# A change to a kernel

A Trainium2 kernel in raw Bass. Each change is traced through the code before it is run; then its result is given, and at the end why.

## The inputs

From the reference program:

~~~python
kernel_name = 'mk_perceiver_d1_seqx_r2_171e0f'
~~~

The reference program's inputs, by name, type and shape:

~~~text
x: float32 [16, 64, 512]
ctx_1024: float32 [16, 1601, 512]
L0_xattn_Wq: float32 [512, 512]
L0_xattn_Wk: float32 [512, 512]
L0_xattn_Wv: float32 [512, 512]
L0_xattn_Wp: float32 [512, 512]
L0_xattn_bp: float32 [512]
L0_attn_Wq: float32 [512, 512]
L0_attn_bq: float32 [512]
L0_attn_Wk: float32 [512, 512]
L0_attn_bk: float32 [512]
L0_attn_Wv: float32 [512, 512]
L0_attn_bv: float32 [512]
L0_attn_Wo: float32 [512, 512]
L0_attn_bo: float32 [512]
L0_ffn_W_fc: float32 [2048, 512]
L0_ffn_W_proj: float32 [512, 2048]
~~~

## The kernel

This version passes the check below. Parts that the changes do not touch are left out, as marked.

~~~python
import numpy as np
import concourse.bass as bass
from concourse import mybir
from contextlib import ExitStack
F32 = mybir.dt.float32
F32R = mybir.dt.float32r
ALU = mybir.AluOpType
ACT = mybir.ActivationFunctionType
AX = mybir.AxisListType
B, N, M, D = 16, 64, 1601, 512
H, DH = 16, 32
FF = 2048
P = 128
DC = D // P
MP = M + M % 2
TOK = B * N
TT = TOK // P
JT = -(-M // P)
JL = M - (JT - 1) * P
MK = JT * P
KW = 402
KC = -(-MP // KW)
KWL = MP - (KC - 1) * KW
NBLK = H * DH // P
HB = P // DH
HQ = HB * N
HALF_T = JT // 2
RING = 3
SCALE = float(DH) ** -0.5
EPS = 1e-5
STORED = (B - 1) * N
VT = JT - 1
LEFT = JL * B
# ... lines 34 to 39 left out
ACT_N = KEYS + VT // 2
DVE_N = VT - VT // 2
TREE_N = 7
# ... lines 43 to 49 stand in the diff
    return P if t < JT - 1 else JL
def ltile(j):
    return min(P, LEFT - j * P)
# ... lines 53 to 78 left out
def three_passes(pe, out, left, right):
    for c in range(DC):
        for n, (a, b) in enumerate(((0, 0), (1, 0), (0, 1))):
            mm = pe.matmul(out, left(a, c), right(b, c),
                           start=(c == 0 and n == 0), stop=(c == DC - 1 and n == 2))
    return mm
# ... lines 85 to 88 left out
TILES = KW // P
BY_QUARTER = [q * KW for q in range(-(-TT // TILES))]
TILES_LEFT = TT - TILES * (len(BY_QUARTER) - 1)
def tiles_of(q):
    return TILES if q < len(BY_QUARTER) - 1 else TILES_LEFT
class Context:
    def __init__(self, nc, ctx):
        self.raw = ctx.enter_context(nc.sbuf_tensor("y_raw", [P, DC * MP], F32))
        self.parts = ctx.enter_context(nc.sbuf_tensor("y_parts", [P, 2, DC, MP], F32R))
        self.keep = ctx.enter_context(nc.sbuf_tensor("w_keep", [P, 2, DC, D], F32R))
        raw = self.raw
        parts = self.parts[:].rearrange("p s c m -> p s (c m)")
        self.rows = raw[:, 0:DC * TOK]
        self.w_raw = raw[:, DC * TOK:DC * TOK + DC * D].rearrange("p (c e) -> p c e", c=DC)
        self.att = parts[:, :, 0:DC * TOK].rearrange("p s (c t) -> p s c t", c=DC)
        side = BY_QUARTER[-1] + TILES_LEFT * P
        assert side + D <= MP and 2 * D <= side
        self.w_side = [self.parts[:, :, :, at:at + D] for at in (side, 0, D)]
    def outputs(self, s, q):
        return self.parts[:, s, :, BY_QUARTER[q]:BY_QUARTER[q] + tiles_of(q) * P]
    def attended(self, s, c, t):
        at = BY_QUARTER[t // TILES] + t % TILES * P
        return self.parts[:, s, c, at:at + P]
# ... lines 112 to 117 left out
class Shared:
    def __init__(self, nc, ctx, context):
        sb = lambda n, s, d=F32: ctx.enter_context(nc.sbuf_tensor(n, s, d))
        sem = lambda n: ctx.enter_context(nc.semaphore(n))
        self.wk_s, self.wv_s = context.keep, sb("wv_s", [P, 2, DC, D], F32R)
        self.k_sb = sb("k_sb", [P, 2, MK])
        self.context = context
        self.y_in = [sem(f"y_in{q}") for q in range(KC)]
        self.y_hi_ok, self.y_lo_ok = sem("y_hi_ok"), sem("y_lo_ok")
        self.q_out = sem("q_out")
def prologue(nc, x, yT, wq, wk, q_dram, sh, ident, ones, s_ps):
    ctx = ExitStack()
    with ctx:
        sb = lambda n, s, d=F32: ctx.enter_context(nc.sbuf_tensor(n, s, d))
        sem = lambda n: ctx.enter_context(nc.semaphore(n))
        HALF = TT // 2
        HT = HALF * P
        NQ = NBLK * 2
        PAIR = 2
        y = sh.context
        xs = sb("p_x", [P, TT, D])
        xnT = sb("p_xnT", [P, 2, DC, TOK], F32R)
# ... lines 140 to 146 left out
        x_in = [sem(f"p_x_in{n}") for n in range(TT // PAIR)]
# ... lines 148 to 155 left out
        def _(sp):
            def rows(n):
                at = slice(n * PAIR * P, (n + 1) * PAIR * P)
                sp.dma_start(xs[:, n * PAIR:(n + 1) * PAIR], x[at].rearrange("(t p) d -> p t d", p=P)).then_inc(x_in[n], 16)
# ... lines 160 to 165 left out
            for q in range(KC):
                at, w = kchunk(q)
                sp.dma_start(y.raw[:, DC * at:DC * (at + w)], yT[0, :, DC * at:DC * (at + w)]).then_inc(sh.y_in[q], 16)
            for n in range(NQ):
                half, i = half_of(n)
                sp.wait_ge(q_ok, n + 1)
                sp.dma_start(q_dram[:, i, half * HT:(half + 1) * HT], xs[:, n]).then_inc(sh.q_out, 16)
        @block.gpsimd
        def _(pool):
            pool.memset(ident[:], 0.0).then_inc(ident_ok, 1)
# ... lines 176 to 181 left out
        def _(dve):
            def norm(half):
# ... lines 184 to 186 left out
                for t in tiles:
                    if t % PAIR == 0:
                        dve.wait_ge(x_in[t // PAIR], 16)
# ... lines 190 to 196 left out
                dve.wait_ge(root_ok, half + 1)
# ... lines 198 to 203 left out
                dve.tensor_scalar(ve[:, 3, at], ve[:, 4, at], -0.5, 1.5, ALU.mult, ALU.add).then_inc(ln_step, 1)
# ... lines 205 to 210 left out
            def low(half):
                for t in range(half * HALF, (half + 1) * HALF):
                    dve.wait_ge(xt_hi, t + 1)
                    at = slice(t * P, (t + 1) * P)
                    dve.tensor_tensor(xnT[:, 1, :, at], t_ps[t % 4][:].rearrange("p (c q) -> p c q", c=DC),
                                      xnT[:, 0, :, at].bitcast(F32), ALU.subtract).then_inc(xt_lo, 1)
            def context_low(q):
                dve.wait_ge(sh.y_hi_ok, q + 1)
                dve.tensor_tensor(y.part(1, q), y.quarter(q), y.part(0, q).bitcast(F32),
                                  ALU.subtract).then_inc(sh.y_lo_ok, 1)
# ... lines 221 to 231 left out
        def _(act):
            def root(half):
                at = slice(half * HALF, (half + 1) * HALF)
                act.wait_ge(var_ok, half + 1)
                act.activation(ve[:, 1, at], ve[:, 0, at], ACT.Sqrt).then_inc(root_ok, 1)
            def high(half):
                for t in range(half * HALF, (half + 1) * HALF):
                    act.wait_ge(turned, t + 1)
                    act.activation(xnT[:, 0, :, t * P:(t + 1) * P],
# ... lines 241 to 244 left out
            def context_high(q):
                act.wait_ge(sh.y_in[q], 16)
                act.activation(y.part(0, q), y.quarter(q), ACT.Copy).then_inc(sh.y_hi_ok, 1)
# ... lines 248 to 253 left out
            act.activation(sh.wk_s[:, 0], wk_raw[:], ACT.Copy).then_inc(wk_hi, 1)
# ... lines 255 to 265 left out
        def _(pe):
            def turn(half):
                for t in range(half * HALF, (half + 1) * HALF):
# ... lines 269 to 271 left out
                    for c in range(DC):
                        mm = pe.transpose(t_ps[t % 4][:, c * P:(c + 1) * P], xs[:, t, c * P:(c + 1) * P], ident[:])
                    mm.then_inc(turned, 1)
            def product(n, c, a, b, start=False, stop=False):
                half, i = half_of(n)
                return pe.matmul(q_bank[n % 4], wq_s[:, a, c, i * P:(i + 1) * P],
                                 xnT[:, b, c, half * HT:(half + 1) * HT], start=start, stop=stop)
            def first_queries(units):
                pe.wait_ge(wq_hi, 1)
                pe.wait_ge(xt_hi, HALF)
                for n in units:
                    for c in range(DC):
                        product(n, c, 0, 0, start=(c == 0))
                pe.wait_ge(wq_lo, 1)
                for n in units:
                    for c in range(DC):
                        product(n, c, 1, 0)
                pe.wait_ge(xt_lo, HALF)
                for n in units:
                    for c in range(DC):
                        mm = product(n, c, 0, 1, stop=(c == DC - 1))
                    mm.then_inc(q_ps, 1)
            def queries(units):
                for n in units:
                    half, i = half_of(n)
                    pe.wait_ge(xt_lo, HALF * (half + 1))
                    if n >= 4:
                        pe.wait_ge(q_ok, n - 3)
                    three_passes(pe, q_bank[n % 4], lambda a, c: wq_s[:, a, c, i * P:(i + 1) * P],
                                 lambda a, c: xnT[:, a, c, half * HT:(half + 1) * HT]).then_inc(q_ps, 1)
            pe.wait_ge(ident_ok, 2)
            turn(0)
# ... lines 304 to 310 stand in the diff
        sem = lambda n: ctx.enter_context(nc.semaphore(n))
        y, k_sb = sh.context, sh.k_sb
        y_in, y_hi_ok, y_lo_ok = sh.y_in, sh.y_hi_ok, sh.y_lo_ok
        v_sb = sb("v_sb", [P, JT, D])
        q_sb = sb("q_sb", [P, NBLK, N])
        with ExitStack() as first:
            first.enter_context(nc.sbuf_tensor("first_blocks", [P, NBLK - 1, JT, HQ], F32))
            left_parts = first.enter_context(nc.sbuf_tensor("left_parts", [P, LEFT_SLOTS, 2, DC, P], F32R))
# ... lines 319 to 324 left out
        ring = [ctx.enter_context(nc.psum_tensor(f"ring{i}", [P, 512], F32)) for i in range(RING)]
        small_ps = ctx.enter_context(nc.psum_tensor("small_ps", [P, 512], F32))
# ... lines 327 to 334 left out
        wp_lo, out_lo, x_in = sem("wp_lo"), sem("out_lo"), sem("x_early")
# ... lines 336 to 341 left out
        o_raw = y.rows.rearrange("p (c t) -> p c t", c=DC)
        block = ctx.enter_context(nc.Block())
        def bank(unit):
            return ring[place(unit) % RING]
        def left_bank(j):
            return ring[(KEYS + j) % RING]
        def left_raw(j):
            return left_rows[:, j, :].rearrange("p (c m) -> p c m", c=DC)
        def last_bank(i):
            return ring[i] if i < RING else small_ps
# ... lines 352 to 354 left out
        def row(n):
            a, b = PIECES[n]
            return peak_rows[:].unsqueeze(1).broadcast_to((P, b - a, HQ))
        def stored(q):
            return slice(q * TILES * P, min(q * TILES * P + tiles_of(q) * P, STORED))
# ... lines 360 to 366 left out
        def _(sp):
            def load(batch, q):
                at, w = kchunk(q)
                sp.dma_start(y.raw[:, DC * at:DC * (at + w)],
                             yT[bass.ds(batch, 1), :, DC * at:DC * (at + w)].rearrange("a p m -> (a p) m")
                             ).then_inc(y_in[q], 16)
            def load_q(batch):
                sp.dma_start(q_sb[:], q_dram[:, :, bass.ds(batch * N, N)]).then_inc(q_in, 16)
            def store(batch):
                sp.wait_ge(o_out, NBLK * (batch + 1))
                sp.dma_start(o_dram[:, :, bass.ds(batch * N, N)], o_sb[:]).then_inc(o_stored, 16)
            def load_left(batch):
                sp.dma_start(v_sb[0:JL, VT, :], v_left[bass.ds(batch * JL, JL), :]).then_inc(v_in, 16)
            def store_left(j):
                m = ltile(j)
                sp.wait_ge(*((left_act, j // 2 + 1) if j % 2 else (left_dve, j // 2 + 1)))
                sp.dma_start(v_left[j * P:j * P + m, :], left_rows[0:m, j, :]).then_inc(left_stored, 16)
# ... lines 384 to 396 left out
            sp.dma_start(wv_raw, wv.rearrange("(c p) e -> p c e", p=P)).then_inc(wv_in, 16)
            sp.wait_ge(sh.q_out, 16 * 2 * NBLK)
            load_q(0)
            sp.dma_start(left_rows, y_left).then_inc(left_in, 16)
# ... lines 401 to 404 left out
            sp.dma_start(y.w_raw, wp.rearrange("(c p) e -> p c e", p=P)).then_inc(wp_in, 16)
            sp.wait_ge(o_stored, 16 * (B - 1))
            for q in range(len(BY_QUARTER)):
# ... lines 408 to 415 stand in the diff
                done, at = len(PIECES) * (NBLK * b + i), SUMS * (NBLK * b + i)
                acc = fold[:, i, :]
                pool.wait_ge(turn_ok, NBLK * b + i + 1)
                pool.wait_ge(exp_ok, done + 1)
                pool.tensor_tensor(acc, prob[:, i, 0, :], prob[:, i, 1, :], ALU.add).then_inc(sum_step, 1)
                for t in range(2, JT):
                    if t in (PIECES[1][0], PIECES[2][0]):
                        pool.wait_ge(exp_ok, done + 2 + (t == PIECES[2][0]))
                    pool.wait_ge(sum_step, at + t - 1)
                    m = jtile(t)
                    pool.tensor_tensor(acc[0:m], acc[0:m], prob[0:m, i, t, :], ALU.add).then_inc(sum_step, 1)
# ... lines 427 to 432 stand in the diff
                if c == 0:
                    reached(act, s_full, 2 * NBLK * b + 2 * i - 2)
                at, w = kchunk(c)
# ... lines 436 to 453 left out
            def score(b, i, h):
# ... lines 455 to 458 left out
                act.activation(prob[:, i, a:z, :].rearrange("p t (g q) -> p t g q", g=HB),
                               s_ps[:, :, 0:(z - a) * N].rearrange("p g (t q) -> p t g q", q=N),
# ... lines 461 to 471 left out
            def gather(q):
                act.wait_ge(o_back[q], 16)
                act.wait_ge(full, UNITS * (B - 1) + KEYS + LAST_V[q] + 1)
                act.activation(stored_part(0, q), o_raw[:, :, stored(q)], ACT.Copy).then_inc(out_hi, 1)
            def value_weights():
                act.wait_ge(wv_in, 16)
                act.activation(sh.wv_s[:, 0], wv_raw, ACT.Copy).then_inc(wv_hi, 1)
# ... lines 479 to 506 left out
            def values_phase(b, more):
# ... lines 508 to 517 left out
                else:
                    act.wait_ge(wp_in, 16)
                    act.activation(y.keep[:, 0], y.w_raw, ACT.Copy).then_inc(wp_hi, 1)
# ... lines 521 to 550 left out
        def _(dve):
# ... lines 552 to 566 left out
            def wide(i):
                return fold[:, i::NBLK - i, :]
            def largest(b, i, h):
                at = TREE_N * (NBLK * b + i)
                if h == 0:
                    reached(dve, pv_ok, NBLK * b + i + 1 - NBLK)
                    dve.wait_ge(s_out, 2 * NBLK * b + 2 * i + 1)
                    dve.tensor_tensor(wide(i), prob[:, i, 0:2, :], prob[:, i, 2:4, :], ALU.max).then_inc(tree, 1)
                    dve.wait_ge(tree, at + 1)
                    dve.tensor_tensor(wide(i), wide(i), prob[:, i, 4:6, :], ALU.max).then_inc(tree, 1)
                    return
                dve.wait_ge(s_out, 2 * NBLK * b + 2 * i + 2)
                for n, t in enumerate((6, 8, 10)):
                    dve.wait_ge(tree, at + 2 + n)
                    dve.tensor_tensor(wide(i), wide(i), prob[:, i, t:t + 2, :], ALU.max).then_inc(tree, 1)
# ... lines 582 to 591 left out
            def subtract(b, i):
                dve.wait_ge(row_ok, NBLK * b + i + 1)
                for n in range(len(PIECES)):
                    dve.tensor_tensor(piece(i, n), piece(i, n), row(n), ALU.subtract).then_inc(sub_ok, 1)
# ... lines 596 to 603 left out
            def gather(q):
                dve.wait_ge(out_hi, q + 1)
                dve.tensor_tensor(stored_part(1, q), o_raw[:, :, stored(q)], stored_part(0, q).bitcast(F32),
                                  ALU.subtract).then_inc(out_lo, 1)
# ... lines 608 to 611 left out
            def keys_phase(b, past):
                if past:
                    output(b - 1, 0)
                else:
                    dve.wait_ge(wv_hi, 1)
                    dve.tensor_tensor(sh.wv_s[:, 1], wv_raw, sh.wv_s[:, 0].bitcast(F32),
# ... lines 618 to 622 left out
                for i in (1, 2):
# ... lines 624 to 629 left out
                    elif i == 1:
# ... lines 631 to 638 left out
            def values_phase(b, more):
# ... lines 640 to 652 left out
                if more:
                    low(b + 1, 1)
                else:
# ... lines 656 to 666 stand in the diff
                    gather(1)
            keys_phase(0, False)
            values_phase(0, True)
# ... lines 670 to 675 left out
            gather(2)
# ... lines 677 to 682 left out
        def _(pe):
            def emptied(b, unit):
# ... lines 685 to 689 left out
                elif u >= KEYS:
# ... lines 691 to 693 left out
            def keys(b, i, c):
# ... lines 695 to 699 left out
                three_passes(pe, bank(unit)[:, 0:w], lambda s, d: sh.wk_s[:, s, d, i * P:(i + 1) * P],
                             lambda s, d: y.parts[:, s, d, at:at + w]).then_inc(full, 1)
            def values(b, t):
                emptied(b, KEYS + t)
                three_passes(pe, bank(KEYS + t)[:], lambda s, d: y.parts[:, s, d, t * P:(t + 1) * P],
                             lambda s, d: sh.wv_s[:, s, d, :]).then_inc(full, 1)
            def left_emptied(j):
                pe.wait_ge(*((left_act, j // 2 + 1) if j % 2 else (left_dve, j // 2 + 1)))
            def left_values(j):
# ... lines 709 to 714 left out
                three_passes(pe, left_bank(j)[0:m, :], lambda s, d: left_parts[:, j % LEFT_SLOTS, s, d, 0:m],
                             lambda s, d: sh.wv_s[:, s, d, :]).then_inc(left_full, 1)
            def scores(b, i, h):
# ... lines 718 to 723 left out
                for t in range(a, z):
                    for g in range(HB):
                        rows = slice(g * DH, (g + 1) * DH)
                        for side in range(2):
                            at = t * P + side * N
                            mm = pe.matmul(s_ps[side * N:(side + 1) * N, g, (t - a) * N:(t - a + 1) * N],
                                           k_sb[rows, i % 2, at:at + N], q_sb[rows, i, :], start=True, stop=True)
                mm.then_inc(s_full, 1)
            def turn(b, i):
# ... lines 733 to 745 left out
            def weigh(b, i, at=small_ps):
# ... lines 747 to 758 left out
                for g in range(HB):
                    mm = pe.matmul(at[g * DH:(g + 1) * DH, N:2 * N], ones[:, 0:DH], fold[:, i, g * N:(g + 1) * N],
                                   start=True, stop=True)
                mm.then_inc(pv_ok, 1)
            def batch(b, past):
# ... lines 764 to 779 left out
                for i in (2, 3):
# ... lines 781 to 785 left out
                    turn(b, i - 2)
# ... lines 787 to 802 left out
                if past:
                    small_output(b - 1, 3)
                    turn(b, 2)
# ... lines 806 to 808 left out
                if not past:
                    small_rows(b, 1)
                    turn(b, 2)
# ... lines 812 to 816 left out
                small_rows(b, 2)
                turn(b, 3)
                values(b, 6)
# ... lines 820 to 830 stand in the diff
            batch(B - 1, True)
# ... lines 832 to 844 stand in the diff
        self.product, self.turn = product, turn
        self.xn = rows.rearrange("p (t d) -> p t d", t=TT)
        self.stats, self.mv, self.ve = sb("stats", [P, TT, 6]), sb("mv", [P, TT, 2]), sb("ve", [P, 5, TT])
        self.biased, self.added, self.step, self.var_ok, self.root_ok = (
# ... lines 849 to 855 stand in the diff
    def pe_turn(self, pe, tiles):
        for t in tiles:
            pe.wait_ge(self.xn_ok, t + 1)
            if t >= 4:
                pe.wait_ge(self.lo_ok, t - 3)
            for c in range(DC):
                mm = pe.transpose(self.turn[t % 4][:, c * P:(c + 1) * P], self.xn[:, t, c * P:(c + 1) * P],
                                  self.ident[:])
            mm.then_inc(self.turned, 1)
    def act_root(self, act, half):
        at = slice(half * self.HALF, (half + 1) * self.HALF)
        act.wait_ge(self.var_ok, half + 1)
        act.activation(self.ve[:, 1, at], self.ve[:, 0, at], ACT.Sqrt).then_inc(self.root_ok, 1)
    def act_high(self, act, tiles):
        for t in tiles:
            act.wait_ge(self.turned, t + 1)
            act.activation(self.xnT[:, 0, :, t * P:(t + 1) * P],
                           self.turn[t % 4].rearrange("p (c q) -> p c q", c=DC), ACT.Copy).then_inc(self.hi_ok, 1)
    def dve_low(self, dve, tiles):
        for t in tiles:
            dve.wait_ge(self.hi_ok, t + 1)
            dve.tensor_tensor(self.xnT[:, 1, :, t * P:(t + 1) * P],
                              self.turn[t % 4].rearrange("p (c q) -> p c q", c=DC),
                              self.xnT[:, 0, :, t * P:(t + 1) * P].bitcast(F32), ALU.subtract).then_inc(self.lo_ok, 1)
# ... lines 880 to 892 stand in the diff
        dve.wait_ge(step, self.n)
        for t in tiles:
            dve.bn_aggr(mv[:, t, :], self.stats[:, t, :]).then_inc(step, 1)
# ... lines 896 to 901 stand in the diff
        for out, a, b in ((3, 2, 2), (4, 3, 0)):
            dve.wait_ge(step, self.n)
            dve.tensor_tensor(ve[:, out, at], ve[:, a, at], ve[:, b, at], ALU.mult).then_inc(step, 1)
            self.n += 1
        dve.wait_ge(step, self.n)
        dve.tensor_scalar(ve[:, 3, at], ve[:, 4, at], -0.5, 1.5, ALU.mult, ALU.add).then_inc(step, 1)
        self.n += 1
        dve.wait_ge(step, self.n)
        dve.tensor_tensor(ve[:, 4, at], ve[:, 2, at], ve[:, 3, at], ALU.mult).then_inc(step, 1)
        self.n += 1
        dve.wait_ge(step, self.n)
# ... lines 913 to 919 stand in the diff
    GROUPS = [range(0, 4), range(4, 6), range(6, 8)]
    LAST_TILES = GROUPS[-1]
    BANKS = [(0, 1, 2, 3), (0, 1), (2, 3)]
    ALL = len(GROUPS) * FB
    LEVELS = spike_levels(STEPS, BETA)
    OPS = STEPS + 1
    PER_BLOCK = 2
    RAW, WIDE, OWN, HELD, AS, HS, HB = 3, 6, 5, 13, 2, 3, 4
# ... lines 928 to 930 left out
    HALF = OutputAndNorm.HALF
# ... lines 932 to 934 left out
    ctx = ExitStack()
    with ctx:
        sb = lambda n, s, d=F32: ctx.enter_context(nc.sbuf_tensor(n, s, d))
        sem = lambda n: ctx.enter_context(nc.semaphore(n))
        bv_sb, b_col = sb("bv_sb", [P, D]), sb("b_col", [P, 2, NBLK])
        small = sb("sa_small", [P, CHAIN, 3, H])
        t_bank = ctx.enter_context(nc.psum_tensor("t_bank", [P, 512], F32))[:]
        o_banks = ctx.enter_context(nc.psum_tensor("o_banks", [P, 2, 512], F32))
        ring = ctx.enter_context(nc.psum_tensor("ring_bank", [P, 512], F32))[:]
# ... lines 944 to 950 stand in the diff
            sa = lambda n, s, d=F32: attn.enter_context(nc.sbuf_tensor(n, s, d))
            qT, kT = sa("qT", [P, NBLK, TOK]), sa("kT", [P, NBLK, TOK])
            al_sb = sa("al_sb", [P, 4, 4 * N])
            w_qk = sa("aw_raw", [P, 2, DC, D])
            sc = sa("sa_chain", [P, CHAIN, H, N])
        f_raw = sb("f_raw", [P, RAW, 2 * D])
# ... lines 957 to 963 stand in the diff
        pT = context.w_raw.rearrange("p c e -> p (c e)").rearrange("p (k j b n) -> p k j b n", k=2, j=H // 2, b=2)
        att = xnT
        relu, sq = context.w_raw[:, 0:2], context.w_raw[:, 2:4]
# ... lines 967 to 973 stand in the diff
        wo_in, wo_hi, wo_lo, al_in = sem("wo_in"), sem("wo_hi"), sem("wo_lo"), sem("al_in")
        sw_in = [sem(f"sa_sw_in{n}") for n in range(TT // 2)]
        s_full, s_out, max_ok, sub_ok, exp_ok = sem("sa_s_full"), sem("sa_s_out"), sem("sa_max"), sem("sa_sub"), sem("sa_exp")
# ... lines 977 to 984 left out
        block = ctx.enter_context(nc.Block())
        def att_tile(a, c, t):
            return att[:, a, c, t * P:(t + 1) * P]
        def turn_bank(t, n):
            bank = t_bank if t < 5 else wide[2 * ((t - 5) % 2) + n]
            return bank.rearrange("p (j b q) -> p j b q", j=4, b=2)
# ... lines 991 to 997 stand in the diff
            return n % FB + MISSING * (n // FB)
        def last_use(load):
            return load - HELD + (FB - MISSING) * ((load - HELD) // MISSING)
        def place_of(load):
            slot = load % HELD
            if slot < WIDE:
                return context.parts[:].rearrange("p s c m -> p s (c m)")[:, :, slot * 2 * D:(slot + 1) * 2 * D]
            if slot < WIDE + OWN:
                return w_own[:, slot - WIDE]
            at = (slot - WIDE - OWN) * 2 * D
            return context.keep[:].rearrange("p s c e -> p s (c e)")[:, :, at:at + 2 * D]
# ... lines 1009 to 1018 left out
        def _(sp):
            def swapped(pair):
                at = slice(2 * pair, 2 * pair + 2)
# ... lines 1022 to 1039 stand in the diff
            for pair in range(TT // 2):
                swapped(pair)
            sp.wait_ge(s_full, TT)
            for n in range(LOADS):
                if n >= RAW:
                    sp.wait_ge(w_lo, n - RAW + 1)
                sp.dma_start(f_raw[:, n % RAW, :], w_ffn[n % FB]).then_inc(w_in[n % RAW], 16)
            for t in range(TT):
                sp.wait_ge(done, t + 1)
                sp.dma_start(out[t * P:(t + 1) * P, :], x_sb[:, t, :]).then_inc(stored, 16)
            sp.wait_ge(stored, 16 * TT)
        @block.gpsimd
        def _(pool):
            def subtract(t):
                k = t % CHAIN
                pool.wait_ge(max_ok, t + 1)
                pool.tensor_tensor(sc[:, k], sc[:, k], small[:, k, 0, :].unsqueeze(2).broadcast_to((P, H, N)),
                                   ALU.subtract).then_inc(sub_ok, 1)
            def divide(t):
                k = t % CHAIN
# ... lines 1060 to 1071 stand in the diff
                pool.tensor_tensor(x_sb[:, t, :], x_sb[:, t, :], bo_row, ALU.add).then_inc(so.biased, 1)
            subtract(0)
            subtract(1)
# ... lines 1075 to 1093 left out
        def _(act):
            def attention_weights(n):
                act.wait_ge(aw_in[n], 16)
                act.activation(w_s[n][:, 0], w_raw[n], ACT.Copy).then_inc(aw_hi, 1)
            def qk(u):
                half, n, i = qk_unit(u)
                act.wait_ge(qk_full, u + 1)
                act.activation((qT, kT)[n][:, i, half * 512:(half + 1) * 512], qk_bank(u), ACT.Identity,
# ... lines 1102 to 1127 left out
            co.act_root(act, 0)
            attention_weights(0)
            co.act_high(act, range(HALF))
            co.act_root(act, 1)
            act.wait_ge(co.full, TT - AHEAD_OUT)
            attention_weights(1)
            act.wait_ge(b_in, 32)
# ... lines 1135 to 1141 left out
            act.activation(context.keep[:, 0], context.w_raw, ACT.Copy).then_inc(wo_hi, 1)
# ... lines 1143 to 1190 left out
            for n in range(ALL + 1):
# ... lines 1192 to 1210 left out
                elif n < ALL and n >= FB and n % FB in range(FB // 2, FB // 2 + MISSING):
                    weights(FB + MISSING * (n // FB - 1) + n % FB - FB // 2)
        @block.vector
        def _(dve):
            def attention_weights(n):
                dve.wait_ge(aw_hi, n + 1)
                dve.tensor_tensor(w_s[n][:, 1], w_raw[n], w_s[n][:, 0].bitcast(F32), ALU.subtract).then_inc(aw_lo, 1)
            def value(t):
                dve.wait_ge(v_full, t + 1)
                dve.tensor_tensor(v_sb[:, t, :], v_bank(t), bv_sb[:], ALU.add).then_inc(v_out, 1)
            def soft(t):
# ... lines 1222 to 1225 left out
                elif t == CHAIN - 1:
                    dve.wait_ge(so.biased, TT)
                dve.scalar_tensor_tensor(sc[:, k].rearrange("p (g i) n -> p g (i n)", g=4), s_ps[:, :, 0:4 * N],
                                         SCALE, al_sb[:], ALU.mult, ALU.add).then_inc(s_out, 1)
                dve.wait_ge(s_out, t + 1)
                dve.tensor_reduce(small[:, k, 0, :], sc[:, k], AX.X, ALU.max).then_inc(max_ok, 1)
            def normal(t):
                k = t % CHAIN
                dve.wait_ge(exp_ok, t + 1)
                dve.tensor_reduce(small[:, k, 1, :], sc[:, k], AX.X, ALU.add).then_inc(sum_ok, 1)
# ... lines 1236 to 1243 left out
            def neuron(t, k, y, total):
                if k == 0:
                    return dve.tensor_scalar(total, y, LEVELS[0], None, ALU.is_gt)
                if k == STEPS:
                    return dve.scalar_tensor_tensor(x_sb[:, t, :], total, 1.0 / STEPS, x_sb[:, t, :],
                                                    ALU.mult, ALU.add)
                return dve.scalar_tensor_tensor(total, y, LEVELS[k], total, ALU.is_gt, ALU.add)
# ... lines 1251 to 1270 left out
            def hidden_low(n):
                w = tokens(n)[1]
                dve.wait_ge(h_hi, n + 1)
# ... lines 1274 to 1281 stand in the diff
            co.dve_norm(dve, 1)
            attention_weights(1)
            co.dve_low(dve, range(HALF, TT))
            attention_weights(2)
            dve.wait_ge(bv_in, 16)
# ... lines 1287 to 1292 left out
            dve.tensor_tensor(context.keep[:, 1], context.w_raw, context.keep[:, 0].bitcast(F32),
# ... lines 1294 to 1317 left out
            so.dve_add(dve, range(0, 1))
            low(4)
            so.dve_add(dve, range(1, 2))
            normal(7)
            low(5)
            so.dve_add(dve, range(2, 3))
            low(6)
            so.dve_add(dve, range(3, 4))
            so.dve_norm(dve, 0)
            so.dve_add(dve, range(4, 5))
            low(7)
            so.dve_add(dve, range(5, 6))
            so.dve_low(dve, range(HALF))
            so.dve_add(dve, range(6, TT))
            so.dve_norm(dve, 1)
            q = 0
            for n in range(ALL + 1):
                end = q
                if n < ALL and n % FB >= AHEAD:
                    end = max(q, min(q + PER_BLOCK, OPS * GROUPS[n // FB][0]))
# ... lines 1338 to 1341 left out
                if q < end:
# ... lines 1343 to 1346 left out
                for q in range(q, end):
                    spikes(q)
                q = max(q, end)
            for q in range(q, OPS * LAST_TILES[0]):
                spikes(q)
            first = OPS * LAST_TILES[0]
            op = [0, 0]
            sent = [0]
            def last(j):
# ... lines 1356 to 1358 left out
                else:
                    dve.wait_ge(spike, first + before[j] + 1)
# ... lines 1361 to 1374 left out
            dve.wait_ge(spike, first + before[0] + 1)
# ... lines 1376 to 1379 left out
            dve.wait_ge(spike, first + before[1] + 1)
            dve.sem_inc(done, 1)
        @block.tensor
# ... lines 1383 to 1397 stand in the diff
                    pe.wait_ge(v_out, u - 7)
                elif u > 10:
                    pe.wait_ge(qk_out, u)
                else:
                    pe.wait_ge(qk_out, u - 1)
                three_passes(pe, qk_bank(u), lambda a, c: w_s[n][:, a, c, i * P:(i + 1) * P],
                             lambda a, c: xnT[:, a, c, half * 512:(half + 1) * 512]).then_inc(qk_full, 1)
            def value(t):
                pe.wait_ge(aw_lo, 3)
                if t < 2:
                    pe.wait_ge(co.lo_ok, TT)
                elif t == 2:
# ... lines 1410 to 1412 left out
                three_passes(pe, v_bank(t), lambda a, c: xnT[:, a, c, t * P:(t + 1) * P],
                             lambda a, c: w_s[2][:, a, c, :]).then_inc(v_full, 1)
            def scores(t):
# ... lines 1416 to 1418 left out
                for i in range(4):
                    for g in range(4):
                        rows = slice(g * DH, (g + 1) * DH)
                        for b in range(2):
                            at = slice(t * P + b * N, t * P + (b + 1) * N)
                            mm = pe.matmul(s_ps[b * N:(b + 1) * N, g, i * N:(i + 1) * N], qT[rows, i, at],
                                           kT[rows, i, at], start=True, stop=True)
                mm.then_inc(s_full, 1)
            def transposes(t, n):
# ... lines 1428 to 1431 left out
                elif t < 5:
                    pe.wait_ge(pT_ok, 2 * t + n)
                elif t < 7:
# ... lines 1435 to 1438 left out
                for j in range(4):
                    mm = pe.transpose(bank[:, j].rearrange("p b q -> p (b q)"),
                                      sc[:, t % CHAIN, 2 * (4 * n + j):2 * (4 * n + j + 1)].rearrange(
                                          "p h n -> p (h n)"), ident[:])
                mm.then_inc(turned, 1)
            def weigh(t):
# ... lines 1445 to 1448 left out
                for pair in range(2):
                    for b in range(2):
                        for a in range(2):
                            rows, i = slice(a * N, (a + 1) * N), 2 * pair + a
                            for g in range(4):
                                v = v_sb if a == b else v_sw
                                mm = pe.matmul(o_ps[g * DH:(g + 1) * DH, a, b, pair, :],
                                               v[rows, t, (4 * i + g) * DH:(4 * i + g + 1) * DH],
                                               pT[rows, t % 2, 2 * g + pair, b, :], start=True, stop=True)
                mm.then_inc(pv_ok, 1)
            def self_out(t):
# ... lines 1460 to 1463 left out
                elif t < 4:
                    pe.wait_ge(so.added, t)
                elif t == 4:
                    pe.wait_ge(pT_ok, 10)
                elif t < 7:
                    pe.wait_ge(so.added, t - 1)
                so.pe_product(pe, t, att_tile, context.keep)
            def hidden(n):
# ... lines 1472 to 1475 left out
                elif n >= 1:
                    pe.wait_ge(so.added, TT - HB + n + 1)
# ... lines 1478 to 1480 left out
                three_passes(pe, h_ps[n % HB][:, 0:w], lambda a, c: fc[:, a, 0, c, :],
                             lambda a, c: xnT[:, a, c, at]).then_inc(h_full, 1)
            def project(n, banks):
# ... lines 1484 to 1489 left out
                for bank in banks:
                    k = BANKS[group].index(bank)
                    for m, (a, b) in enumerate(((0, 0), (1, 0), (0, 1))):
                        mm = pe.matmul(y_ps[bank], h_place(n)[:, a, k * P:(k + 1) * P],
                                       place_of(load_of(n))[:, b, D:2 * D],
# ... lines 1495 to 1497 left out
                    elif n == FB - 1:
                        mm.then_inc(y_tile, 1)
# ... lines 1500 to 1506 stand in the diff
            co.pe_turn(pe, range(HALF, TT))
            for u in range(4, 8):
# ... lines 1509 to 1563 left out
            so.pe_turn(pe, range(HALF))
            self_out(6)
            self_out(7)
            for n in range(ALL + AHEAD + LAG):
                if n < ALL:
                    hidden(n)
                if n == EARLY:
                    so.pe_turn(pe, range(HALF, TT))
                if AHEAD <= n < ALL - FB + AHEAD:
                    project(n - AHEAD, BANKS[(n - AHEAD) // FB])
                elif ALL - FB + AHEAD <= n < ALL + AHEAD:
# ... lines 1575 to 1577 left out
def perceiver(nc, x, yT, y_left, xwq, xwk, xwv, xwp, xbp, awq, abq, awk, abk, awv, abv, awo, abo, w_ffn, alibi,
              out, v_left, q_dram, o_dram):
    ctx = ExitStack()
    with ctx:
        sb = lambda n, s, d=F32: ctx.enter_context(nc.sbuf_tensor(n, s, d))
        ident, ones = sb("ident", [P, P]), sb("ones", [P, P])
        context = Context(nc, ctx)
        s_ps = ctx.enter_context(nc.psum_tensor("s_ps", [P, HB, 512], F32))
# ... lines 1586 to 1595 stand in the diff
    import concourse.bacc as bacc
    from concourse.bass_utils import run_bass_kernel_spmd
    y = np.zeros((B, D, MP), np.float32)
# ... lines 1599 to 1604 left out
    fc = np.asarray(L0_ffn_W_fc).reshape(FF // P, P, DC, P).transpose(0, 3, 2, 1).reshape(FF // P, P, D)
    proj = np.asarray(L0_ffn_W_proj).T.reshape(FF // P, P, D)
# ... lines 1607 to 1609 left out
    def turn(w):
# ... lines 1611 to 1613 left out
    arrays = {
        "x": np.asarray(x).reshape(TOK, D), "yT": np.concatenate(quarters, axis=2), "y_left": left,
        "xwq": L0_xattn_Wq, "xwk": L0_xattn_Wk, "xwv": L0_xattn_Wv, "xwp": L0_xattn_Wp, "xbp": L0_xattn_bp,
        "awq": turn(L0_attn_Wq), "abq": columns(L0_attn_bq), "awk": turn(L0_attn_Wk), "abk": columns(L0_attn_bk),
        "awv": turn(L0_attn_Wv), "abv": L0_attn_bv, "awo": turn(L0_attn_Wo), "abo": L0_attn_bo,
        "w_ffn": np.stack([fc, proj], axis=2).reshape(FF // P, P, 2 * D), "alibi": bias,
# ... lines 1620 to 1625 left out
    out = nc.dram_tensor("out", (TOK, D), F32, kind="ExternalOutput").ap()
    v_left = nc.dram_tensor("v_left", (LEFT, D), F32, kind="Internal").ap()
    q_dram = nc.dram_tensor("q_scratch", (P, NBLK, TOK), F32, kind="Internal").ap()
    o_dram = nc.dram_tensor("o_scratch", (P, NBLK, STORED), F32, kind="Internal").ap()
    perceiver(nc, **given, out=out, v_left=v_left, q_dram=q_dram, o_dram=o_dram)
    result = run_bass_kernel_spmd(nc, [arrays], core_ids=[0])
    return result.results[0]["out"].reshape(B, N, D)
~~~

## The check

Each version is built for the chip and then run in the instruction-level simulator with its race detector on. The run must end, and the outputs must be finite and agree with the reference within bounds. A version can fail by a data race, a semaphore race, a deadlock, NaN or inf, wrong values, a read of memory that it has not written, or a refusal by the build. The simulator fills memory that was never written with NaN and refuses most reads of bytes that still belong to an earlier tile. The race detector takes semaphore waits and drains, with what follows from them, as order. Queue order serves between TensorE's matmuls and transposes, except in the row-tile case below; on another engine it does not order a compute instruction's write after an earlier compute instruction's read, whatever the distance. It also counts as data races, when nothing orders them, two engines on one PSUM bank and 32-partition quadrant, reads included; two matmuls from different row tiles of one tiling mode into one bank and quadrant; and two Pool instructions in which different Q7 cores both read or both write the same 16 partitions, the cores being counted from each operand's start partition. A wait on an engine's compute instruction covers its earlier compute instructions. Most reads of SBUF or PSUM bytes last written under another tensor's name are refused, padding included.

## Change 1, to the kernel above

~~~diff
--- before.py
+++ after.py
@@ -43,7 +43,8 @@
 PIECES = ((0, 4), (4, 8), (8, JT))
 SUMS = JT - 1
 LAST_V = (3, 6, 9, VT - 1)
-AHEAD_OUT = 2
+AHEAD_OUT = 4
+ROWS_AHEAD = 3
 def kchunk(c):
     return c * KW, KW if c < KC - 1 else KWL
 def jtile(t):
@@ -304,7 +305,7 @@
             first_queries(range(NBLK - 1))
             turn(1)
             queries(range(NBLK - 1, NQ))
-def cross_attention(nc, x, yT, y_left, v_left, q_dram, o_dram, wv, wp, sh, ident, ones, s_ps):
+def cross_attention(nc, x, yT, y_left, v_left, q_dram, o_dram, wv, wp, bp, sh, ident, ones, s_ps):
     ctx = ExitStack()
     with ctx:
         sb = lambda n, s, d=F32: ctx.enter_context(nc.sbuf_tensor(n, s, d))
@@ -408,8 +409,10 @@
                 at = stored(q)
                 sp.dma_start(o_raw[:, :, at], o_dram[:, :, at]).then_inc(o_back[q], 16)
             sp.wait_ge(wp_lo, 1)
-            sp.dma_start(y.w_raw, x[0:DC * P].rearrange("(t p) d -> p t d", p=P)).then_inc(x_in, 16)
-            sp.wait_ge(x_in, 16)
+            sp.dma_start(y.w_raw[:, ROWS_AHEAD, :], bp.rearrange("(a d) -> a d", a=1).broadcast_to((P, D))
+                         ).then_inc(x_in, 16)
+            sp.dma_start(y.w_raw[:, 0:ROWS_AHEAD], x[0:ROWS_AHEAD * P].rearrange("(t p) d -> p t d", p=P)
+                         ).then_inc(x_in, 16)
         @block.gpsimd
         def _(pool):
             def totals(b, i):
@@ -427,6 +430,9 @@
             with pool.Fori(0, B) as b:
                 for i in range(NBLK):
                     totals(b, i)
+            pool.wait_ge(x_in, 32)
+            for t in range(ROWS_AHEAD):
+                pool.tensor_tensor(y.w_raw[:, t, :], y.w_raw[:, t, :], y.w_raw[:, ROWS_AHEAD, :], ALU.add)
         @block.scalar
         def _(act):
             def key(b, i, c):
@@ -656,11 +662,10 @@
                     dve.wait_ge(wp_hi, 1)
                     dve.tensor_tensor(y.keep[:, 1], y.w_raw, y.keep[:, 0].bitcast(F32),
                                       ALU.subtract).then_inc(wp_lo, 1)
+                    gather(0)
                 value(b, 10)
                 if more:
                     low(b + 1, 2)
-                else:
-                    gather(0)
                 if more:
                     low(b + 1, 3)
                 else:
@@ -820,11 +825,14 @@
                 spread_peaks(b, 3)
                 for t in range(7, VT):
                     values(b, t)
-            def out_ahead(t):
+            def out_ahead(t, chunks=range(DC)):
                 pe.wait_ge(wp_lo, 1)
-                pe.wait_ge(out_lo, 1)
+                pe.wait_ge(out_lo, t // TILES + 1)
                 pe.wait_ge(s_out, 2 * NBLK * B)
-                three_passes(pe, s_ps[:, t, :], lambda s, d: y.attended(s, d, t), lambda s, d: y.keep[:, s, d, :])
+                for c in chunks:
+                    for n, (a, w) in enumerate(((0, 0), (1, 0), (0, 1))):
+                        pe.matmul(s_ps[:, t, :], y.attended(a, c, t), y.keep[:, w, c, :],
+                                  start=(c == 0 and n == 0), stop=(c == DC - 1 and n == 2))
             batch(0, False)
             with pe.Fori(1, B - 1) as b:
                 batch(b, True)
@@ -832,13 +840,17 @@
             out_ahead(0)
             small_rows(B - 1, 3)
             weigh(B - 1, 0, last_bank(0))
+            out_ahead(1, range(0, 2))
             weigh(B - 1, 1, last_bank(1))
+            out_ahead(1, range(2, DC))
+            out_ahead(2, range(0, 2))
             weigh(B - 1, 2, last_bank(2))
+            out_ahead(2, range(2, DC))
             weigh(B - 1, 3, last_bank(3))
-            out_ahead(1)
+            out_ahead(3)
 class OutputAndNorm:
     HALF = TT // 2
-    def __init__(self, nc, ctx, tag, x, xnT, rows, ident, product, turn, there=0):
+    def __init__(self, nc, ctx, tag, x, xnT, rows, ident, product, turn, there=0, biased_rows=None):
         sb = lambda n, s, d=F32: ctx.enter_context(nc.sbuf_tensor(f"{tag}_{n}", s, d))
         sem = lambda n: ctx.enter_context(nc.semaphore(f"{tag}_{n}"))
         self.x, self.xnT, self.ident = x, xnT, ident
@@ -849,7 +861,7 @@
             sem("biased"), sem("added"), sem("step"), sem("var"), sem("root"))
         self.xn_ok, self.full, self.turned, self.hi_ok, self.lo_ok = (
             sem("xn_ok"), sem("full"), sem("turned"), sem("hi_ok"), sem("lo_ok"))
-        self.n, self.there = 0, there
+        self.n, self.there, self.biased_rows = 0, there, biased_rows
     def pe_product(self, pe, t, attended, w):
         three_passes(pe, self.product[t], lambda a, c: attended(a, c, t),
                      lambda a, c: w[:, a, c, :]).then_inc(self.full, 1)
@@ -880,13 +892,19 @@
     def dve_add(self, dve, tiles):
         x = self.x
         for t in tiles:
-            dve.wait_ge(self.biased, t + 1)
+            row = x[:, t, :]
+            if self.biased_rows is None:
+                dve.wait_ge(self.biased, t + 1)
+            elif t < ROWS_AHEAD:
+                row = self.biased_rows[:, t, :]
+            else:
+                dve.wait_ge(self.biased, t + 1 - ROWS_AHEAD)
             reached(dve, self.full, t + 1 - self.there)
-            dve.tensor_tensor(x[:, t, :], self.product[t], x[:, t, :], ALU.add).then_inc(self.added, 1)
+            dve.tensor_tensor(x[:, t, :], self.product[t], row, ALU.add).then_inc(self.added, 1)
             dve.wait_ge(self.added, t + 1)
             dve.bn_stats(self.stats[:, t, :], x[:, t, :]).then_inc(self.step, 1)
             self.n += 1
-    def dve_norm(self, dve, half):
+    def dve_norm(self, dve, half, between=()):
         mv, ve, step = self.mv, self.ve, self.step
         tiles = range(half * self.HALF, (half + 1) * self.HALF)
         at = slice(half * self.HALF, (half + 1) * self.HALF)
@@ -896,6 +914,7 @@
             self.n += 1
         dve.wait_ge(step, self.n)
         dve.tensor_scalar_add(ve[:, 0, at], mv[:, at, 1], EPS).then_inc(self.var_ok, 1)
+        self.dve_add(dve, between)
         dve.wait_ge(self.root_ok, half + 1)
         dve.reciprocal(ve[:, 2, at], ve[:, 1, at]).then_inc(step, 1)
         self.n += 1
@@ -913,7 +932,7 @@
         for t in tiles:
             dve.tensor_scalar(self.xn[:, t, :], self.x[:, t, :], mv[:, t, 0:1], ve[:, 4, t:t + 1],
                               ALU.subtract, ALU.mult).then_inc(self.xn_ok, 1)
-def attention_and_feed_forward(nc, x, bp, attn_w, attn_b, wo, bo, alibi, w_ffn, context, x_sb, xnT, ident, out, s_ps):
+def attention_and_feed_forward(nc, x, attn_w, attn_b, wo, bo, alibi, w_ffn, context, x_sb, xnT, ident, out, s_ps):
     CHAIN = 3
     FB = FF // P
     STEPS, BETA = 5, 0.9
@@ -944,7 +963,8 @@
         wide = [s_ps[:, n, :] for n in range(4)]
         o_bank = [o_banks[:, n, :] for n in range(2)]
         o_ps = o_banks[:, :, 0:4 * N].rearrange("p a (b i q) -> p a b i q", b=2, i=2)
-        co = OutputAndNorm(nc, ctx, "co", x_sb, xnT, context.rows, ident, wide + wide, [t_bank] + o_bank + [ring], AHEAD_OUT)
+        co = OutputAndNorm(nc, ctx, "co", x_sb, xnT, context.rows, ident, wide + [ring] + wide[:3], [t_bank] + o_bank + [ring], AHEAD_OUT,
+                           context.w_raw)
         so = OutputAndNorm(nc, ctx, "so", x_sb, xnT, context.rows, ident,
                            [ring] * HALF + [t_bank, ring, t_bank, o_bank[0]], wide)
         with ExitStack() as attn:
@@ -957,7 +977,7 @@
         h_s = sb("f_h", [P, HS, 2, 512], F32R)
         w_own = sb("f_w", [P, OWN, 2, 2 * D], F32R)
         bias_rows = sc[:, CHAIN - 1].rearrange("p h n -> p (h n)")
-        bp_row, bo_row = bias_rows[:, 0:D], bias_rows[:, D:2 * D]
+        bp_row, bo_row = context.w_raw[:, ROWS_AHEAD, :], bias_rows[:, D:2 * D]
         w_raw, w_s = [w_qk[:, 0], w_qk[:, 1], context.w_raw], context.w_side
         v_sb = context.rows.rearrange("p (t d) -> p t d", t=TT)
         v_sw = w_qk[:].rearrange("p a c e -> p (a c) e")
@@ -967,7 +987,7 @@
         y_sb = context.rows.rearrange("p (t d) -> p t d", t=TT)
         acc = y_sb[:, len(GROUPS[0]):]
         y_ps, h_ps = wide, [o_bank[1], ring, t_bank, o_bank[0]]
-        x_in, bp_in, bo_in, b_in, bv_in = [sem(f"x_in{n}") for n in range(TT // 2)], sem("bp_in"), sem("bo_in"), sem("b_in"), sem("bv_in")
+        x_in, bo_in, b_in, bv_in = [sem(f"x_in{n}") for n in range(2)], sem("bo_in"), sem("b_in"), sem("bv_in")
         aw_in = [sem(f"aw_in{n}") for n in range(3)]
         aw_hi, aw_lo, qk_full, qk_out, v_full, v_out = (sem("aw_hi"), sem("aw_lo"), sem("qk_full"), sem("qk_out"),
                                                         sem("v_full"), sem("v_out"))
@@ -991,7 +1011,7 @@
         def qk_unit(u):
             return u // 8, u // 4 % 2, u % 4
         def qk_bank(u):
-            return wide[u % 4] if u < 8 else t_bank if u == 9 else ring
+            return wide[(u + 3) % 4] if u < 8 else t_bank if u == 9 else ring
         def v_bank(t):
             return t_bank if t == 1 else ring
         def load_of(n):
@@ -1022,18 +1042,19 @@
                 sp.wait_ge(v_out, 2 * pair + 2)
                 sp.dma_start(v_sw[0:N, at, :], v_sb[N:P, at, :]).then_inc(sw_in[pair], 16)
                 sp.dma_start(v_sw[N:P, at, :], v_sb[0:N, at, :]).then_inc(sw_in[pair], 16)
-            sp.dma_start(bp_row, bp.rearrange("(a d) -> a d", a=1).broadcast_to((P, D))).then_inc(bp_in, 16)
-            for n in range(2, 4):
-                sp.dma_start(x_sb[:, 2 * n:2 * n + 2], x[2 * n * P:(2 * n + 2) * P].rearrange(
-                    "(t p) d -> p t d", p=P)).then_inc(x_in[n], 16)
-            for n in range(2):
-                sp.dma_start(w_raw[n], attn_w[n].rearrange("(c p) e -> p c e", p=P)).then_inc(aw_in[n], 16)
+            def rows(n, first, end):
+                sp.dma_start(x_sb[:, first:end], x[first * P:end * P].rearrange("(t p) d -> p t d", p=P)).then_inc(x_in[n], 16)
+            rows(0, ROWS_AHEAD, HALF)
+            sp.dma_start(w_raw[0], attn_w[0].rearrange("(c p) e -> p c e", p=P)).then_inc(aw_in[0], 16)
+            rows(1, HALF, TT)
+            sp.dma_start(w_raw[1], attn_w[1].rearrange("(c p) e -> p c e", p=P)).then_inc(aw_in[1], 16)
             for n, b in enumerate(attn_b[:2]):
                 sp.dma_start(b_col[:, n, :], b).then_inc(b_in, 16)
             sp.dma_start(bv_sb[:], attn_b[2].rearrange("(a d) -> a d", a=1).broadcast_to((P, D))).then_inc(bv_in, 16)
             sp.dma_start(al_sb[:].rearrange("p g k -> p (g k)"), alibi.broadcast_to((P, H * N))).then_inc(al_in, 16)
             sp.dma_start(bo_row, bo.rearrange("(a d) -> a d", a=1).broadcast_to((P, D))).then_inc(bo_in, 16)
-            sp.wait_ge(co.biased, HALF)
+            sp.wait_ge(co.biased, TT - ROWS_AHEAD)
+            sp.wait_ge(co.added, ROWS_AHEAD)
             sp.dma_start(w_raw[2], attn_w[2].rearrange("(c p) e -> p c e", p=P)).then_inc(aw_in[2], 16)
             sp.wait_ge(aw_lo, 3)
             sp.dma_start(context.w_raw, wo.rearrange("(c p) e -> p c e", p=P)).then_inc(wo_in, 16)
@@ -1060,12 +1081,9 @@
                 pool.wait_ge(rec_ok, t + 1)
                 pool.tensor_tensor(sc[:, k], sc[:, k], small[:, k, 2, :].unsqueeze(2).broadcast_to((P, H, N)),
                                    ALU.mult).then_inc(pr_ok, 1)
-            pool.wait_ge(bp_in, 16)
-            for t in range(TT):
-                if t in (HALF, HALF + 2):
-                    pool.wait_ge(x_in[t // 2], 16)
-                row = context.w_raw[:, t, :] if t < HALF else x_sb[:, t, :]
-                pool.tensor_tensor(x_sb[:, t, :], row, bp_row, ALU.add).then_inc(co.biased, 1)
+            for t in range(ROWS_AHEAD, TT):
+                pool.wait_ge(x_in[t // HALF], 16)
+                pool.tensor_tensor(x_sb[:, t, :], x_sb[:, t, :], bp_row, ALU.add).then_inc(co.biased, 1)
             pool.wait_ge(bo_in, 16)
             for t in range(TT):
                 pool.wait_ge(co.xn_ok, t + 1)
@@ -1274,8 +1292,7 @@
                 dve.tensor_tensor(h_place(n)[:, 1], sq[:, n % AS, 0:w], h_place(n)[:, 0].bitcast(F32),
                                   ALU.subtract).then_inc(h_lo, 1)
             co.dve_add(dve, range(HALF))
-            co.dve_norm(dve, 0)
-            co.dve_add(dve, range(HALF, HALF + 1))
+            co.dve_norm(dve, 0, range(HALF, HALF + 1))
             attention_weights(0)
             co.dve_low(dve, range(HALF))
             co.dve_add(dve, range(HALF + 1, TT))
@@ -1383,15 +1400,15 @@
         def _(pe):
             def cross_out(tiles):
                 for t in tiles:
-                    if t >= 4:
-                        pe.wait_ge(co.added, t - 3)
+                    if t > AHEAD_OUT:
+                        pe.wait_ge(co.added, t - AHEAD_OUT)
                     co.pe_product(pe, t, context.attended, context.keep)
             def qk(u):
                 half, n, i = qk_unit(u)
                 pe.wait_ge(aw_lo, n + 1)
                 pe.wait_ge(co.lo_ok, HALF * (half + 1))
                 if u < 4:
-                    pe.wait_ge(co.added, HALF + u + 1)
+                    pe.wait_ge(co.added, HALF + u + (u > 0))
                 elif u < 8:
                     pe.wait_ge(qk_out, u - 3)
                 elif u < 10:
@@ -1500,7 +1517,9 @@
                     elif n == ALL - 1:
                         mm.then_inc(last_first, 1)
             cross_out(range(AHEAD_OUT, TT - 1))
-            co.pe_turn(pe, range(HALF))
+            co.pe_turn(pe, range(HALF - 1))
+            pe.wait_ge(co.added, AHEAD_OUT + 1)
+            co.pe_turn(pe, range(HALF - 1, HALF))
             cross_out(range(TT - 1, TT))
             for u in range(4):
                 qk(u)
@@ -1586,10 +1605,10 @@
         with ExitStack() as first:
             sh = Shared(nc, first, context)
             prologue(nc, x, yT, xwq, xwk, q_dram, sh, ident, ones, s_ps)
-            cross_attention(nc, x, yT, y_left, v_left, q_dram, o_dram, xwv, xwp, sh, ident, ones, s_ps)
+            cross_attention(nc, x, yT, y_left, v_left, q_dram, o_dram, xwv, xwp, xbp, sh, ident, ones, s_ps)
         x_sb = sb("x_sb", [P, TT, D])
         xnT = sb("xnT", [P, 2, DC, TOK], F32R)
-        attention_and_feed_forward(nc, x, xbp, (awq, awk, awv), (abq, abk, abv), awo, abo, alibi, w_ffn, context, x_sb,
+        attention_and_feed_forward(nc, x, (awq, awk, awv), (abq, abk, abv), awo, abo, alibi, w_ffn, context, x_sb,
                                    xnT, ident, out, s_ps)
 def kernel(x, ctx_1024, L0_xattn_Wq, L0_xattn_Wk, L0_xattn_Wv, L0_xattn_Wp, L0_xattn_bp, L0_attn_Wq, L0_attn_bq,
            L0_attn_Wk, L0_attn_bk, L0_attn_Wv, L0_attn_bv, L0_attn_Wo, L0_attn_bo, L0_ffn_W_fc, L0_ffn_W_proj):
~~~

### Trace

Step 1. The hunks, in order.
- `AHEAD_OUT` goes 2 to 4, and `ROWS_AHEAD = 3` is new.
- `cross_attention` takes `bp`.
- SP: `y.w_raw` slot 3 gets the bias row and slots 0..2 get x tiles 0..2. Both increment `x_in`, and SP's wait on it goes.
- Pool: a wait for `x_in` 32, then three adds in `y.w_raw`, with no increment.
- DVE: `gather(0)` moves ahead of `value(b, 10)`.
- PE: `out_ahead` takes chunks and waits for `out_lo` per quarter. Tiles 0..3 go into `s_ps` banks 0..3, between the `weigh` calls.
- `OutputAndNorm`: `biased_rows`; `dve_norm` gets `between`.
- Second block: the product banks become `wide + [ring] + wide[:3]`, `bp_row` becomes `w_raw` slot 3, `x_in` has two semaphores and `bp_in` goes. `qk_bank` rotates.
- SP row loads, the wait before `w_raw[2]`, the Pool bias loop, the DVE order, the waits in `cross_out` and `qk`, and the split `pe_turn` change. The calls follow.

Step 2. Early rows. Could the DMAs overwrite Wp while it is read? SP waits for `wp_lo` 1. DVE raises it on the subtract that reads `y.w_raw`, after waiting for `wp_hi`, so ACT's read is also past. Shapes: the bias is (1, 512) broadcast to (128, 512) into slot 3, and `x[0:384]` becomes (128, 3, 512) into slots 0..2. The bytes are disjoint. Two DMAs share `x_in`, and the DMA page warns that a partial count proves nothing. The only wait is for 32, the sum of both, so it implies that both landed. No DMA is left outstanding at the block's end, since Pool consumes that total.

Step 3. Pool adds. `y.w_raw[:, t, :]` plus slot 3, in place, t = 0..2, fp32 in SBUF: legal on Pool. All operands start at partition 0, so each core keeps its own 16 partitions and no add reads another's output. The adds raise nothing; what orders DVE's read in the next block? That DVE reads `biased_rows[:, t, :]` with no wait on Pool. In the version before, the final `out_ahead` matmuls raised nothing either, and `there` let DVE read products 0 and 1 with no positive `full` count. That check passed with the same two blocks, so leaving a `nc.Block()` orders the engines' completed work. The block's own code is not printed, and this is the point with the most residual doubt.

Step 4. Does `gather(0)` before `value(b, 10)` close a cycle? It waits for `out_hi` 1, raised by ACT after `o_back[0]` and `full` through value tile 3. ACT's position for it is left out. Only DVE's `value(10)` lies between the old and new places in the last batch, as the `low` calls are under `more`. So a cycle needs ACT's `gather(0)` to depend on `value(10)`. PE stops at `out_ahead(0)` until `out_lo` 1, so nothing PE issues after it can be required. Before it come values up to 11 over a ring of three; unit 11 would reuse the bank of unit 8 if `place` keeps the order. That definition is left out, but nothing printed makes a cycle. The o_back DMAs are issued before SP's `wp_lo` wait and need only `o_stored`. For memory, quarter 0 occupies columns 0..383 of `parts`; value tiles 0..2 read those, and ACT waits past tile 3.

Step 5. `out_ahead`. Tiles 0, 1 and 2 have t // 3 = 0 and wait for `out_lo` 1; tile 3 is in quarter 1 (columns 402..529) and waits for 2. DVE raises that in `gather(1)`, inside `values_phase`, and PE has nothing after `out_ahead(3)` that could be awaited. For tile 1, chunks 0,1 start with `start` at c=0,n=0; `weigh(1)` writes `ring[1]`; chunks 2,3 end with `stop` at c=3,n=2. Does the interruption clear the partial sum? The Trainium skill's PSUM page limits a first matmul's clearing to its own 2 KiB bank and quadrants, and `s_ps[:, 1, :]` is a different bank from `ring[1]`. Banks 2 and 3 of `s_ps` were last read by ACT's scores, covered by `s_out` 2*NBLK*B. The three passes match `three_passes` in pairing.

Step 6. Products in the second block. PE runs tiles 4, 5, 6. Tile 4 goes to `ring` with no wait, its first use in this block. Tile 5 goes to `wide[0]` after `added` 1, tile 6 to `wide[1]` after 2, tile 7 to `wide[2]` after 3. Each count covers the earlier occupant. `pe_turn` uses `t_bank`, two `o_bank`s and, for tile 3, `ring`, which holds product 4. The new `wait_ge(co.added, AHEAD_OUT + 1)` is 5, after DVE has read product 4. Can DVE reach 5? It adds 0..3, then inside `dve_norm(0)` adds tile 4, needing `biased` 2 and `full` 1; both come without PE's turns. No cycle.

Step 7. The `step` counts. `dve_norm` waits for n, issues `var_ok`, then `dve_add` raises `step` once through `bn_stats` with `self.n += 1`, then the reciprocal raises it again with its own `n`. Every later wait uses the updated n. The `so` calls pass an empty `between`. `ve[:, 0]` is not touched by the inserted add.

Step 8. Bias and rows. Pool runs t = 3..7: `x_in[0]` for tile 3, `x_in[1]` for 4..7, agreeing with `rows(0, 3, 4)` and `rows(1, 4, 8)`. `biased` counts 1..5, and DVE waits for t - 2: tile 3 for 1, tile 7 for 5. Tiles 0..2 of `x_sb` are first written by DVE's add, before `bn_stats` waits for `added`. Pool's later `bo_row` add waits for `xn_ok`. Is `context.w_raw` overwritten too soon by `w_raw[2]`? SP waits for `biased` 5 (last read of slot 3) and `added` 3 (last read of slots 0..2). Both are needed and both are there. `bo_row` still has its half of `sc`, guarded by `bo_in`.

Step 9. `qk` banks. u=0 is `wide[3]`, waiting for `added` 4 (product 3). u=1 is `wide[0]`, waiting for 6 (product 5); u=2 `wide[1]`, 7; u=3 `wide[2]`, 8. All match. u=4..7 repeat the rotation with `qk_out` u-3, the previous tenant. DVE's adds of 5..7 need `full` up to 4, which precedes `qk` on PE. ACT's `co.full` wait becomes 4, the number of products 4..7, so `w_side[1]` at columns 0..511 is written after all `attended` reads.

Step 10. Weighing. No certain or possible fault emerges on the printed lines. The riskiest new access is PE's transpose of tile 3 into `ring` over product 4; `pe.wait_ge(co.added, AHEAD_OUT + 1)` closes it. The remaining doubt is the unprinted ACT position of `gather(0)` and the block exit after the Pool adds. The forecast is a pass.

Verdict before the run: it passes the check (chance of passing: 86 in 100).

### Result

The version passed the check. It also gave the right result on a Trainium2 chip.

## Why change 1 passed

A near version failed with a data race:

~~~text
PsumBankConflict: PSUM bank conflict (core 0): PE WRITE(s_ps) and the earlier DVE READ(s_ps) both use PSUM bank 0, partitions 0-31, and nothing orders them: the earlier instruction is DVE instruction #1088 and engine PE is only synchronized with DVE instructions through #1087.
Prior Instruction I-6114 : DVE TensorTensor wait:S[co_full]>=2 out=[dt.float32@x_sb_set+2560:[[4096, 128], [1, 512]]] in=[dt.float32@s_ps_set:[[2048, 128], [1, 512]], dt.float32@x_sb_set+2560:[[4096, 128], [1, 512]]] op=AluOpType.add  update:S[co_added]++1
[cut]
~~~

From that version to this one:

~~~diff
--- before.py
+++ after.py
@@ -1012,5 +1012,5 @@
             return u // 8, u // 4 % 2, u % 4
         def qk_bank(u):
-            return wide[u % 4] if u < 8 else t_bank if u == 9 else ring
+            return wide[(u + 3) % 4] if u < 8 else t_bank if u == 9 else ring
         def v_bank(t):
             return t_bank if t == 1 else ring
@@ -1409,5 +1409,5 @@
                 pe.wait_ge(co.lo_ok, HALF * (half + 1))
                 if u < 4:
-                    pe.wait_ge(co.added, HALF + u + 1)
+                    pe.wait_ge(co.added, HALF + u + (u > 0))
                 elif u < 8:
                     pe.wait_ge(qk_out, u - 3)
~~~

It could most easily have broken where the first query products reuse the banks of the last cross-output products. With `wide + [ring] + wide[:3]`, tiles 5, 6 and 7 occupy `wide[0]`, `wide[1]` and `wide[2]`; `wide[3]` still holds product 3.

The near version put unit 0 in `wide[u % 4]`, bank 0, behind `HALF + u + 1`, that is `added` 5. That covers tile 4, while bank 0 needs tile 5's add, count 6. The message's DVE read shows it: `x_sb_set+2560` is 5 * 512, tile 5, waiting for `co_full` 2 and incrementing `co_added`. The PE writer is not named beyond `s_ps` bank 0, but the two lines that differ set the bank and the wait of `qk`, and `qk(0)` is the first PE write to that bank after product 5.

Here `wide[(u + 3) % 4]` gives unit 0 `wide[3]` and `HALF + u + (u > 0)` gives 4, past product 3. Units 1 to 3 use `wide[0]` to `wide[2]` behind 6, 7 and 8, the adds of tiles 5, 6 and 7. Units 4 to 7 wait for `qk_out` u - 3, the previous tenant.

The rule that two engines may not touch one bank and quadrant unordered comes from the message and the Trainium skill's PSUM page. The near version on a chip: not run.

The trace in hindsight. The forecast was right. Step 9 decided it: its banks and counts (4, 6, 7, 8) recount correctly, and they are what the near version lacked. Step 10 instead ranked the transpose of tile 3 into `ring` as riskiest; that access is indeed closed by `added` 5. Steps 4 and 10 rested on left-out lines for ACT's `gather(0)`, and step 3 inferred the order at the block's exit from the earlier pass. The simulator run settles both for the checker: no deadlock and no race on the Pool adds. The chip's right result agrees but does not by itself prove that order.

To carry over. When a change moves products to other PSUM banks, recompute for each later user of a bank which tile was last there and which count covers that tile's read. An unchanged wait can fall one short.
